# A change to a kernel

A Trainium2 kernel in raw Bass. Each change is traced through the code before it is run; then its result is given, and at the end why.

## The kernel

This version passes the check below. Parts that the changes do not touch are left out, as marked.

~~~python
from contextlib import ExitStack
import concourse.bass as bass
from concourse import mybir
F32 = mybir.dt.float32
F32R = mybir.dt.float32r
ALU = mybir.AluOpType
# ... lines 7 to 28 stand in the diff
        put(-0.5, "load_stack")
# ... lines 30 to 39 stand in the diff
        for j in range(2):
            put(1.3 + j, "v_turn", j)
            put(2.2 + j, "v_out", j)
        for st in (2, 3):
            put(6.6 + 2 * (st - 2), "mask_turn", st)
            put(7.6 + 2 * (st - 2), "mask_out", st)
    if g == 7 and more:
        put(-0.7, "load_mask")
        for st in (0, 1):
            put(14.6 + 4 * st, "mask_turn", st)
# ... lines 50 to 57 stand in the diff
            x = first + gap * d
# ... lines 59 to 76 stand in the diff
    if last and g == 5:
        put(3.5, "recip", 0)
    return [e for _, _, e in sorted(at, key=lambda x: (x[0], x[1]))]
def prologue():
    at = []
    for src in range(2):
        at += [("x_load", src, 0), ("x_load", src, 1)]
        for d in range(8):
            at.append(("x_turn", src, d))
            if d + 2 < 8:
                at.append(("x_load", src, d + 2))
            at += [("x_hi", src, d), ("x_lo", src, d)]
        if src == 0:
# ... lines 90 to 99 stand in the diff
                at += [("mask_turn", m - 5), ("mask_out", m - 5)]
            if m >= 7:
                at += [("p1", i) for i in range(4 * (m - 7), min(4 * (m - 6), 16))]
            if m == 10:
                at += [("shift_neg",), ("shift_turn",), ("shift_out",)]
    return at
def attention_kernel(nc, x, ctx, mask, wq, bq, wk, bk, wv, bv, wo, bo, gamma, beta, out):
    B, L, D = x.shape
    S = ctx.shape[1]
    KV = wk.shape[1]
    HD = 32
    NG = KV // HD
    GH = D // KV
    KD = D // P
    LT, ST = L // P, S // P
    SCALE = float(HD) ** -0.5
    EPS = 1e-6
    NB = B
    assert (L, S, GH * HD, NG, KD) == (512, 512, P, 8, 8)
    STEPS = [timeline(g, True, False) for g in range(NG)]
    LAST = [timeline(g, False, True) for g in range(NG)]
    FIRST = prologue()
# ... lines 122 to 133 left out
        for g, step in enumerate(steps):
# ... lines 135 to 146 left out
    def use0(t, key):
        return FIRST0.index(key) + 1 if isinstance(t, int) and t < 0 else 20 * (t + 1) + BODY0.index(key) + 1
# ... lines 149 to 153 left out
    with ExitStack() as stack:
        def sb(name, shape, dt, where=stack):
            return where.enter_context(nc.sbuf_tensor(name, shape, dt))
        def sem(name):
            return stack.enter_context(nc.semaphore(name))
        def dram(name, shape, dt):
            return nc.dram_tensor(name, shape, dt, kind="Internal").ap()
        q_hi_d = dram("q_hi_d", [NB * NG, P, L], F32)
        q_lo_d = dram("q_lo_d", [NB * NG, P, L], F32)
        k_hi_d = dram("k_hi_d", [NB * 2, P, S], F32)
        k_lo_d = dram("k_lo_d", [NB * 2, P, S], F32)
        o_d = dram("o_d", [NB * NG, P, L], F32)
        r_d = dram("r_d", [NB * NG, GH, L], F32)
        ri_d = dram("ri_d", [NB * NG, GH, L], F32)
        w_hi = sb("w_hi", [P, KD, D + 2 * KV], F32R)
        w_lo = sb("w_lo", [P, KD, D + 2 * KV], F32R)
        xT_hi = sb("xT_hi", [P, KD, L], F32R)
        xT_lo = sb("xT_lo", [P, KD, L], F32R)
        x_raw = sb("x_raw", [P, 2, L], F32)
        ident = sb("ident", [P, P], F32)
        ones = sb("ones", [P, HD], F32)
        bq_c = sb("bq_c", [P, NG], F32)
        bq_s = sb("bq_s", [P, NG], F32)
        bkv_c = sb("bkv_c", [P, 4], F32)
        eps_c = sb("eps_c", [P, 1], F32)
# ... lines 179 to 185 stand in the diff
                return sb(name, shape, dt, first_part)
            mask_l = sb1("mask_l", [P, LT, S], F32)
            mask_s = sb1("mask_s", [P, ST, L], F32)
            probs = sb1("probs", [P, 8, L], F32)
# ... lines 190 to 200 stand in the diff
        y_sb = sb("y_sb", [P, 2, D], F32)
        z_sb = sb("z_sb", [P, 2, D], F32)
        bo_b = sb("bo_b", [P, D], F32)
        gamma_b = sb("gamma_b", [P, D], F32)
        beta_b = sb("beta_b", [P, D], F32)
        stats = sb("stats", [P, 2, 6], F32)
        mean_var = sb("mean_var", [P, 2], F32)
        std = sb("std", [P, 1], F32)
        rstd = sb("rstd", [P, 1], F32)
        bank = [stack.enter_context(nc.psum_tensor(f"bank{i}", [P, 512], F32)) for i in range(8)]
        S1, S2, O_ps, R_ps, C = bank[0:2], bank[2:4], bank[4], bank[5], bank[6:8]
        Y = bank[0:4]
        consts_ready = sem("consts_ready")
        biases_in = sem("biases_in")
        bias_scaled = sem("bias_scaled")
        w_in = [sem(f"w_in{i}") for i in range(8)]
        w_hi_done, w_lo_done = sem("w_hi_done"), sem("w_lo_done")
# ... lines 218 to 225 stand in the diff
        p1_done, max_done = sem("p1_done"), sem("max_done")
        neg_hi, neg_lo = sem("neg_hi"), sem("neg_lo")
# ... lines 228 to 234 stand in the diff
        rows_in = sem("rows_in")
        o_in = [sem(f"o_in{i}") for i in range(4)]
        normed, on_hi, on_lo = sem("normed"), sem("on_hi"), sem("on_lo")
        res_in = [sem("res_in0"), sem("res_in1")]
        res_bo = sem("res_bo")
        y_full, y_added = sem("y_full"), sem("y_added")
# ... lines 241 to 257 stand in the diff
            for g in range(NG):
                for e in STEPS[g]:
                    do(0, g, e)
            with eng.Fori(1, NB - 1) as t:
                for g in range(NG):
                    for e in STEPS[g]:
                        do(t, g, e)
            for g in range(NG):
                for e in LAST[g]:
# ... lines 267 to 272 stand in the diff
            if d >= 2:
                return use_c(t, d % 2, ("x_turn", src, d - 2))
            if src == 1:
                return use_c(t, d % 2, ("x_turn", 0, d + 6))
            if isinstance(t, int) and t < 0:
                return 0
            return use_c(t - 1, d % 2, ("x_turn", 1, d + 6))
        def mask_use(t, st):
            if st < 2:
                return use1(t - 1, ("mask_turn", st))
            return use1(t, ("mask_turn", st))
        def w_place(n):
            return (n // 2, (n % 2) * 512) if n < 16 else (n - 16, D)
        def rows_of(a, part):
            cut = NG * (NB - 1)
            r = (a[0:cut] if part == 0 else a[cut:NG * NB]).rearrange("g h l -> (g h l)")
# ... lines 289 to 295 left out
        def _(sp):
# ... lines 297 to 302 left out
            for k, n in enumerate(order):
                if k >= 8:
                    sp.wait_ge(w_lo_done, k - 7)
                for cols, src in w_piece(n):
                    sp.dma_start(probs[:, k % 8, cols], src).then_inc(w_in[k % 8], 16)
                if k == 0:
                    with nc.allow_non_contiguous_dma(reason="bias columns, once"):
                        sp.dma_start(bq_c[:, :], bq.rearrange("(g p) -> p g", p=P)).then_inc(biases_in, 16)
                        sp.dma_start(bkv_c[:, 0:2], bk.rearrange("(g p) -> p g", p=P)).then_inc(biases_in, 16)
                        sp.dma_start(bkv_c[:, 2:4], bv.rearrange("(g p) -> p g", p=P)).then_inc(biases_in, 16)
            def do(t, g, e):
                kind = e[0]
                if kind == "x_load":
                    src, d = e[1], e[2]
                    before = use_of_turn(t, src, d)
                    wait(sp, c_full[d % 2], before)
                    dram_in = (ctx, x)[src][t + 1].rearrange("(a p) d -> p a d", p=P)[:, :, d * P:(d + 1) * P]
                    sp.dma_start(x_raw[:, d % 2, :].rearrange("p (a d) -> p a d", a=LT), dram_in)\
                      .then_inc(x_in[d % 2], 16)
                elif kind == "load_mask":
# ... lines 323 to 341 stand in the diff
                    k_hi, k_lo = (a[kr][k0:k0 + HD, :] for a in (k_hi_d, k_lo_d))
                    for i, (q, k) in enumerate(((q_hi, k_hi), (q_lo, k_hi), (q_hi, k_lo))):
                        sp.dma_start(k_stack[b][HD * i:HD * (i + 1), :].bitcast(F32), k).then_inc(stack_in, 16)
                        sp.dma_start(q_stack[b][HD * i:HD * (i + 1), :, :].bitcast(F32), q).then_inc(stack_in, 16)
                elif kind == "shift_out":
                    G = group(t, g) + 1
                    b = (g + 1) % 2
                    wait(sp, c_free[1], use1(t, ("shift_turn", g)))
# ... lines 350 to 357 stand in the diff
                        sp.wait_ge(wo_lo_done, n - 1)
# ... lines 359 to 375 stand in the diff
            sp.dma_start(beta_b[:, :], beta.rearrange("(a d) -> a d", a=1).broadcast_to([P, D])).then_inc(rows_in, 16)
            def load_o(b, g):
                n = NG * b + g
                wait(sp, on_lo, n - 3)
                sp.dma_start(o_raw[:, g % 4, :], o_d[n]).then_inc(o_in[g % 4], 16)
                for h in range(GH):
                    sp.dma_start(r_inv[HD * h:HD * (h + 1), g % 4, :],
                                 ri_d[n][h:h + 1, :].broadcast_to([HD, L])).then_inc(o_in[g % 4], 16)
            def load_res(b, lt):
                T = LT * b + lt
                wait(sp, y_added, 2 * (T - 1))
                sp.dma_start(x_res[:, lt % 2, :], x[b, lt * P:(lt + 1) * P, :]).then_inc(res_in[lt % 2], 16)
            def store(b, lt):
                T = LT * b + lt
                sp.wait_ge(z_done, T + 1)
                sp.dma_start(out[b, lt * P:(lt + 1) * P, :], z_sb[:, lt % 2, :]).then_inc(z_stored[lt % 2], 16)
            sp.wait_ge(ri_stored, 16)
            for g in range(NG):
                load_o(0, g)
                if g == 3:
                    load_res(0, 0)
                    load_res(0, 1)
# ... lines 398 to 417 stand in the diff
        def _(pool):
            nc.gpsimd.memset(ident[:, :], 0.0).then_inc(consts_ready, 1)
            nc.gpsimd.memset(ones[:, :], 1.0).then_inc(consts_ready, 1)
            nc.gpsimd.memset(eps_c[:, :], EPS).then_inc(consts_ready, 1)
            for i in range(2):
                pool.wait_ge(consts_ready, 3 + i)
                nc.gpsimd.memset(k_stack[i][96:98, :].bitcast(F32), 1.0).then_inc(consts_ready, 1)
# ... lines 425 to 430 stand in the diff
                nc.gpsimd.tensor_tensor(w_lo[:, k, c:c + 512], x_raw[:, n % 2, :],
                                        w_hi[:, k, c:c + 512].bitcast(F32), ALU.subtract).then_inc(wo_lo_done, 1)
            def lo(b, g, odd):
                n = NG * b + g
                _, d_lo = halves(odd)
                d_hi, _ = halves(odd)
                pool.wait_ge(on_hi, n + 1)
                nc.gpsimd.tensor_tensor(d_lo[:, g, :], o_raw[:, g % 4, :], d_hi[:, g, :].bitcast(F32),
                                        ALU.subtract).then_inc(on_lo, 1)
            def residual(b, lt):
                T = LT * b + lt
                pool.wait_ge(res_in[lt % 2], 16 * (2 * b + lt // 2 + 1))
                nc.gpsimd.tensor_tensor(x_res[:, lt % 2, :], x_res[:, lt % 2, :], bo_b[:, :], ALU.add)\
                  .then_inc(res_bo, 1)
# ... lines 445 to 447 left out
            def batch_rows(b, odd, more):
                for lt in range(LT):
                    residual(b, lt)
                    if more:
                        lo(b + 1, 2 * lt, 1 - odd)
                        lo(b + 1, 2 * lt + 1, 1 - odd)
            with pool.Fori(0, NB // 2 - 1) as p:
                batch_rows(2 * p, 0, True)
                batch_rows(2 * p + 1, 1, True)
            batch_rows(NB - 2, 0, True)
            batch_rows(NB - 1, 1, False)
        @block.scalar
        def _(act):
            order = list(range(16, 24)) + list(range(16))
            count = [0] * 8
            for k, n in enumerate(order):
                count[k % 8] += 32 if n >= 16 else 16
                act.wait_ge(w_in[k % 8], count[k % 8])
                d, c = w_place(n)
                nc.scalar.activation(w_hi[:, d, c:c + 512], probs[:, k % 8, :], ACT.Copy).then_inc(w_hi_done, 1)
            act.wait_ge(biases_in, 48)
            nc.scalar.mul(bq_s[:, :], bq_c[:, :], SCALE).then_inc(bias_scaled, 1)
            act.wait_ge(bias_scaled, 1)
            def do(t, g, e):
                kind = e[0]
# ... lines 473 to 497 stand in the diff
                    wait(act, pv_done, 4 * NG * t)
                    nc.scalar.activation(v_sb[:, :, j * P:(j + 1) * P],
                                         C[1][:, :].rearrange("p (s d) -> p s d", s=ST), ACT.Copy)\
                      .then_inc(c_free[1], 1)
                elif kind == "mask_out":
                    st = e[1]
                    act.wait_ge(c_full[1], use1(t, ("mask_turn", st)))
                    nt = t + 1 if g == 7 else t
                    wait(act, masked, 128 * nt - 16 + 4 * st + 4 if not (isinstance(nt, int) and nt == 0) else 0)
                    nc.scalar.activation(mask_s[:, st, :], C[1][:, :], ACT.Copy).then_inc(c_free[1], 1)
                elif kind == "shift_out":
                    G = group(t, g) + 1
                    act.wait_ge(c_full[1], use1(t, ("shift_turn", g)))
                    wait(act, shift_in, 32 * G)
                    nc.scalar.activation(shift_rows[:, :], C[1][0:32, 0:P], ACT.Copy).then_inc(c_free[1], 1)
                elif kind == "p2":
                    i = e[1]
# ... lines 515 to 536 stand in the diff
                act.wait_ge(normed, n + 1)
                wait(act, y_full, 8 * (b - 1) if not (isinstance(b, int) and b == 0) else 0)
                nc.scalar.activation(d_hi[:, g, :], o_raw[:, g % 4, :], ACT.Copy).then_inc(on_hi, 1)
            def root(b, lt):
                T = LT * b + lt
                act.wait_ge(y_mv, T + 1)
                nc.scalar.activation(std[:, :], mean_var[:, 1:2], ACT.Sqrt, bias=eps_c[:, :]).then_inc(y_std, 1)
            for g in range(NG):
                hi(0, g, 0)
            def batch_rows(b, odd, more):
                for lt in range(LT):
                    if more:
                        hi(b + 1, 2 * lt, 1 - odd)
                        hi(b + 1, 2 * lt + 1, 1 - odd)
                    root(b, lt)
            batch_rows(0, 0, True)
            batch_rows(1, 1, True)
            with act.Fori(1, NB // 2 - 1) as p:
                batch_rows(2 * p, 0, True)
                batch_rows(2 * p + 1, 1, True)
            batch_rows(NB - 2, 0, True)
            batch_rows(NB - 1, 1, False)
        @block.vector
        def _(dve):
            order = list(range(16, 24)) + list(range(16))
            for k, n in enumerate(order):
                dve.wait_ge(w_hi_done, k + 1)
                d, c = w_place(n)
                nc.vector.tensor_tensor(w_lo[:, d, c:c + 512], probs[:, k % 8, :],
                                        w_hi[:, d, c:c + 512].bitcast(F32), ALU.subtract).then_inc(w_lo_done, 1)
            def do(t, g, e):
# ... lines 568 to 589 stand in the diff
                                                   scale=1.0, scalar=LOWEST, op0=ALU.add, op1=ALU.max,
                                                   accum_out=row_max[:, i:i + 1]).then_inc(max_done, 1)
                elif kind == "shift_neg":
                    G = group(t, g) + 1
                    dve.wait_ge(max_done, 16 * (G + 1))
                    if not (isinstance(t, int) and t < 0):
                        pt, pg = (t, g - 1) if g > 0 else (t - 1, NG - 1)
                        dve.wait_ge(c_full[1], use1(pt, ("shift_turn", pg)))
                    nc.vector.tensor_scalar(shift[:, 0:16], row_max[:, :], -1.0, None, ALU.mult).then_inc(neg_hi, 1)
                    dve.wait_ge(neg_hi, G + 1)
                    nc.vector.scalar_tensor_tensor(out=shift[:, 16:32], in0=row_max[:, :], scalar=-1.0,
                                                   in1=shift[:, 0:16].bitcast(F32), op0=ALU.mult, op1=ALU.subtract)\
                      .then_inc(neg_lo, 1)
                elif kind == "p2":
                    i = e[1]
                    st = i // 4
                    n = 16 * group(t, g) + i
                    if g == 0 and i % 4 == 0:
                        dve.wait_ge(c_free[1], mask_use(t, st))
                    dve.wait_ge(p2_done, n + 1)
                    nc.vector.tensor_tensor(S2[i % 2][:, :], S2[i % 2][:, :], mask_s[:, st, :], ALU.add)\
                      .then_inc(masked, 1)
                elif kind == "recip":
                    dve.wait_ge(r_in, 16)
                    nc.vector.reciprocal(sums[:, 0:EARLY], sums[:, 0:EARLY]).then_inc(r_done, 1)
            walk(dve, do)
            dve.wait_ge(r_in, 32)
            nc.vector.reciprocal(sums[:, EARLY:], sums[:, EARLY:]).then_inc(r_done, 1)
# ... lines 618 to 624 left out
            def rows(b, lt):
# ... lines 626 to 628 left out
                for c in range(2):
                    dve.wait_ge(y_full, 2 * T + c + 1)
                    nc.vector.tensor_tensor(y_sb[:, i, c * 512:(c + 1) * 512], Y[2 * i + c][:, :],
                                            x_res[:, i, c * 512:(c + 1) * 512], ALU.add).then_inc(y_added, 1)
# ... lines 633 to 635 left out
                dve.wait_ge(wo_hi_done, 16)
# ... lines 637 to 639 left out
                wait(dve, z_stored[i], 16 * (2 * b + lt // 2))
                nc.vector.scalar_tensor_tensor(out=z_sb[:, i, :], in0=y_sb[:, i, :], scalar=mean_var[:, 0:1],
                                               in1=gamma_b[:, :], op0=ALU.subtract, op1=ALU.mult).then_inc(y_cen, 1)
# ... lines 643 to 646 left out
                nc.vector.scalar_tensor_tensor(out=z_sb[:, i, :], in0=z_sb[:, i, :], scalar=rstd[:, :],
                                               in1=beta_b[:, :], op0=ALU.mult, op1=ALU.add).then_inc(z_done, 1)
            def batch_rows(b, more):
                for lt in range(LT):
                    if more:
                        norm(b + 1, 2 * lt)
                        norm(b + 1, 2 * lt + 1)
                    rows(b, lt)
# ... lines 655 to 659 left out
        def _(pe):
            pe.wait_ge(consts_ready, 6)
            def do(t, g, e):
                kind = e[0]
                if kind == "x_turn":
                    src, d = e[1], e[2]
                    c = d % 2
                    n = use_c(t, c, ("x_turn", src, d))
                    pe.wait_ge(x_in[c], 16 * (8 * (t + 1) + 4 * src + d // 2 + 1))
                    wait(pe, c_free[c], n - 1)
                    for a in range(LT):
                        mm = nc.tensor.transpose(C[c][:, a * P:(a + 1) * P], x_raw[:, c, a * P:(a + 1) * P],
                                                 ident[:, :])
                    mm.then_inc(c_full[c], 1)
                elif kind == "mm":
                    m, a, b = e[1], e[2], e[3]
                    col = D + m * P if m < 4 else (m - 4) * P
                    if a == 0:
# ... lines 678 to 681 left out
                        wait(pe, c_free[0], use0(t, ("mm", m)) - 1)
                        if m in (0, 4):
                            for c in range(2):
                                pe.wait_ge(c_free[c], use_c(t, c, ("x_turn", m // 4, 6 + c)))
                    for n in range(a, b):
                        d, part = n // 3, n % 3
                        w = (w_lo, w_hi, w_hi)[part]
                        xx = (xT_hi, xT_lo, xT_hi)[part]
                        mm = nc.tensor.matmul(C[0][:, :], w[:, d, col:col + P], xx[:, d, :],
                                              start=(n == 0), stop=(n == 23))
                    if b == 24:
                        mm.then_inc(c_full[0], 1)
                elif kind == "v_turn":
                    j = e[1]
                    n = use1(t, e)
                    wait(pe, c_free[1], n - 1)
                    if j == 0:
                        pe.wait_ge(c_free[0], use0(t - 1, ("mm", 3)))
                    for s in range(ST):
                        mm = nc.tensor.transpose(C[1][:, s * P:(s + 1) * P], vT_sb[:, j, s * P:(s + 1) * P],
                                                 ident[:, :])
                    mm.then_inc(c_full[1], 1)
                elif kind == "mask_turn":
                    st = e[1]
                    n = use1(t, e)
                    wait(pe, c_free[1], n - 1)
                    if st == 0:
                        pe.wait_ge(mask_in, 16 * (t + 2))
                    for a in range(LT):
                        mm = nc.tensor.transpose(C[1][:, a * P:(a + 1) * P], mask_l[:, a, st * P:(st + 1) * P],
                                                 ident[:, :])
                    mm.then_inc(c_full[1], 1)
                elif kind == "shift_turn":
                    G = group(t, g) + 1
                    wait(pe, c_free[1], use1(t, ("shift_turn", g)) - 1)
                    pe.wait_ge(neg_lo, G + 1)
                    nc.tensor.transpose(C[1][0:32, 0:P], shift[:, :].bitcast(F32), ident[:, :])\
                      .then_inc(c_full[1], 1)
                elif kind == "p1":
                    i = e[1]
                    G = group(t, g) + 1
                    b = (g + 1) % 2
                    h, lt = i // 4, i % 4
                    if i == 0:
                        pe.wait_ge(stack_in, 96 * (G + 1))
                    wait(pe, max_done, 16 * G + i - 1)
                    nc.tensor.matmul(S1[i % 2][:, :], q_stack[b][0:96, h, lt * P:(lt + 1) * P], k_stack[b][0:96, :],
                                     start=True, stop=True).then_inc(p1_done, 1)
                elif kind == "p2":
                    i = e[1]
                    G = group(t, g)
                    b = g % 2
                    st, h = i // 4, i % 4
                    if i == 0:
                        pe.wait_ge(shift_in, 32 * (G + 1))
                    wait(pe, exp_done, 16 * G + i - 1)
                    nc.tensor.matmul(S2[i % 2][:, :], k_stack[b][0:98, st * P:(st + 1) * P], q_stack[b][0:98, h, :],
# ... lines 739 to 761 stand in the diff
                pe.wait_ge(on_lo, NG * (b + 1))
                for lt in range(LT):
                    T = LT * b + lt
                    i = lt % 2
                    for c in range(2):
                        if isinstance(b, int) and b == 0 and lt < 2:
                            pe.wait_ge(exp_done, 16 * NG * NB)
                            pe.wait_ge(max_done, 16 * NG * NB)
                        else:
                            pe.wait_ge(y_added, 2 * (T - 2) + c + 1)
                        for k in range(KD):
                            for n, (o, w) in enumerate(((d_hi, w_lo), (d_lo, w_hi), (d_hi, w_hi))):
                                mm = nc.tensor.matmul(Y[2 * i + c][:, :], o[:, k, lt * P:(lt + 1) * P],
                                                      w[:, k, c * 512:(c + 1) * 512],
                                                      start=(k == 0 and n == 0), stop=(k == KD - 1 and n == 2))
                        mm.then_inc(y_full, 1)
# ... lines 778 to 784 left out
def kernel(**inputs):
# ... lines 786 to 791 left out
    for name in _INS:
        a = _np.ascontiguousarray(inputs[name])
        arrays[f"in_{name}_dram"] = a
        args.append(nc.dram_tensor(f"in_{name}_dram", a.shape, _mybir.dt.from_np(a.dtype), kind="ExternalInput").ap())
    shape = inputs["x"].shape
    args.append(nc.dram_tensor("out_0_dram", shape, _mybir.dt.float32, kind="ExternalOutput").ap())
# ... lines 798 to 800 left out
~~~

## The check

Each version is built for the chip and then run in the instruction-level simulator with its race detector on. The run must end, and the outputs must be finite and agree with the reference within bounds. A version can fail by a data race, a semaphore race, a deadlock, NaN or inf, wrong values, a read of memory that it has not written, or a refusal by the build. The simulator fills memory that was never written with NaN and refuses most reads of bytes that still belong to an earlier tile.

## Change 1, to the kernel above

~~~diff
--- before.py
+++ after.py
@@ -7,22 +7,18 @@
 ACT = mybir.ActivationFunctionType
 P = 128
 LOWEST = -3.4028234e38
+HEAD, TAIL = 5, 7
+FILL = 8
 def timeline(g, project, last):
     at = []
     def put(pos, *entry):
         at.append((pos, len(at), entry))
     more = not (last and g == 7)
-    p2_at, p1_at = [], []
-    pos = 0
-    for _ in range(6):
-        p2_at.append(pos)
-        pos += 1
-    for n in range(21):
-        (p2_at if n % 4 == 3 else p1_at).append(pos)
-        pos += 1
-    for _ in range(5):
-        p2_at.append(pos)
-        pos += 1
+    mixed = 32 - HEAD - TAIL
+    inner = 16 - HEAD - TAIL
+    p2_at = list(range(HEAD)) + [HEAD + (mixed * (n + 1)) // (inner + 1) - 1 for n in range(inner)] + \
+        list(range(32 - TAIL, 32))
+    p1_at = [pos for pos in range(32) if pos not in p2_at]
     for i, x in enumerate(p2_at):
         put(x, "p2", i)
     if more:
@@ -30,10 +26,12 @@
         for i, x in enumerate(p1_at):
             put(x, "p1", i)
         put(p1_at[-1] + 0.4, "shift_neg")
-        put(29.5, "shift_turn")
-        put(30.5, "shift_out")
+        put(p2_at[-TAIL] + 0.6, "shift_turn")
+        put(p2_at[-TAIL + 1] + 0.6, "shift_out")
     put(p2_at[1] + 0.1, "pv_before")
-    put(p2_at[3] + 0.1, "out_group")
+    put(p2_at[2] + 0.1, "out_before")
+    put(p2_at[3] + 0.1, "sums_before")
+    put(p2_at[7] + 0.1, "sums_out_before")
     for st in range(3):
         put(p2_at[4 * st + 5] + 0.1, "pv", st)
     if g == 0:
@@ -50,8 +48,8 @@
             put(16.6 + 4 * st, "mask_out", st)
     if project and g in (0, 3):
         src = g // 3
-        first = 11.0 if g == 0 else 1.0
-        gap = (31.0 - first - 3) / 8
+        first = 11.0 if g == 0 else 3.0
+        gap = (31.0 - first - 1) / 8
         for d in range(2):
             put(-0.4, "x_load", src, d)
         for d in range(8):
@@ -59,18 +57,25 @@
             put(x, "x_turn", src, d)
             if d + 2 < 8:
                 put(x + 0.01, "x_load", src, d + 2)
-            put(x + 1.2, "x_hi", src, d)
-            put(x + 1.9, "x_lo", src, d)
+            put(x + 1.0, "x_hi", src, d)
+            put(x + 1.5, "x_lo", src, d)
     if project and g in (1, 2, 4, 5, 6, 7):
-        j0 = 2 * (g - 1) if g < 3 else 4 + 2 * (g - 4)
-        for a in range(2):
-            m = j0 + a
-            for n in range(12):
-                put(16 * a + n + 0.5, "mm", m, 2 * n, 2 * n + 2)
-            kind = "v_keep" if m in (2, 3) else "split"
-            put(16 * a + 12.7, kind, m)
-            if kind == "split":
-                put(16 * a + 14.2, "split_lo", m)
+        m = 2 * (g - 1) if g < 3 else 4 + 2 * (g - 4)
+        where = []
+        for pos in range(2, 32):
+            alone = pos < HEAD or pos >= 32 - TAIL
+            where += [pos + 0.5] * (2 if alone else 1)
+        where += [31.8] * FILL
+        where = sorted(where + where[HEAD:48])[:48] if len(where) < 48 else where[:24] + where[-24:]
+        for n in range(0, 48, 2):
+            put(where[n], "mm", m + n // 24, n % 24, n % 24 + 2)
+        put(where[23] + 0.7, "keep", m, 0)
+        put(where[23] + 1.4, "split", m, 0)
+    if g in (2, 3, 5, 6, 7, 0) and (project or g == 0):
+        m = {2: 1, 3: 3, 5: 5, 6: 7, 7: 9, 0: 11}[g]
+        back = 1 if g == 0 else 0
+        put(0.6, "keep", m, back)
+        put(1.2, "split", m, back)
     if last and g in (1, 2, 3, 4):
         for n in range(4):
             put(4.5 + 7 * n, "wo_hi_lo", 4 * (g - 1) + n)
@@ -90,10 +95,7 @@
             at.append(("load_mask",))
         for m in (range(4) if src == 0 else range(4, 12)):
             at.append(("mm", m, 0, 24))
-            if m in (2, 3):
-                at.append(("v_keep", m))
-            else:
-                at += [("split", m), ("split_lo", m)]
+            at += [("keep", m, 0), ("split", m, 0)]
             if m == 4:
                 at.append(("load_stack",))
             if m in (5, 6):
@@ -179,7 +181,9 @@
         row_max = sb("row_max", [P, 4 * GH], F32)
         shift = sb("shift", [P, 2 * 4 * GH], F32R)
         shift_rows = sb("shift_rows", [2 * 4 * GH, P], F32R)
-        sums = sb("sums", [P, NG * NB * GH * L // P], F32)
+        vT_sb = sb("vT_sb", [P, 2, S], F32)
+        sums = vT_sb[:, :, :].rearrange("p a s -> p (a s)")
+        assert NG * NB * GH * L // P == 2 * S
         EARLY = NG * (NB - 1) * GH * L // P
         with ExitStack() as first_part:
             def sb1(name, shape, dt):
@@ -190,11 +194,10 @@
             q_stack = [sb1(f"q_stack{i}", [98, GH, L], F32R) for i in range(2)]
             k_stack = [sb1(f"k_stack{i}", [98, S], F32R) for i in range(2)]
             v_sb = sb1("v_sb", [P, ST, KV], F32)
-            vT_sb = sb1("vT_sb", [P, 2, S], F32)
+            part = sb1("part", [P, L], F32)
             part_hi = sb1("part_hi", [P, L], F32R)
-            part_lo = sb1("part_lo", [P, L], F32R)
-            o_sb = sb1("o_sb", [P, L], F32)
-            r_sb = sb1("r_sb", [P, L], F32)
+            acc = sb1("acc", [P, GH, L], F32)
+            out_sb = sb1("out_sb", [P, L], F32)
         o_raw = sb("o_raw", [P, 4, L], F32)
         r_inv = sb("r_inv", [P, 4, L], F32)
         x_res = sb("x_res", [P, 2, D], F32)
@@ -218,8 +221,8 @@
         x_in = [sem("x_in0"), sem("x_in1")]
         c_full = [sem("c_full0"), sem("c_full1")]
         c_free = [sem("c_free0"), sem("c_free1")]
-        hi_done = sem("hi_done")
-        biased = sem("biased")
+        x_hi_done = sem("x_hi_done")
+        part_hi_done, part_lo_done = sem("part_hi_done"), sem("part_lo_done")
         qk_stored = sem("qk_stored")
         mask_in = sem("mask_in")
         stack_in = sem("stack_in")
@@ -228,7 +231,8 @@
         shift_in = sem("shift_in")
         p2_done, masked, exp_done = sem("p2_done"), sem("masked"), sem("exp_done")
         pv_done = sem("pv_done")
-        o_out, o_stored = sem("o_out"), sem("o_stored")
+        acc_done, sum_done = sem("acc_done"), sem("sum_done")
+        o_out, r_out, out_stored = sem("o_out"), sem("r_out"), sem("out_stored")
         wo_in = [sem("wo_in0"), sem("wo_in1")]
         wo_hi_done, wo_lo_done = sem("wo_hi_done"), sem("wo_lo_done")
         r_in, r_done, ri_stored = sem("r_in"), sem("r_done"), sem("ri_stored")
@@ -241,17 +245,18 @@
         y_stat, y_mv, y_std, y_rstd, y_cen = (sem(n) for n in ("y_stat", "y_mv", "y_std", "y_rstd", "y_cen"))
         z_done = sem("z_done")
         z_stored = [sem("z_stored0"), sem("z_stored1")]
-        HI_PER_BATCH = 16 + 2 + 8
-        HI_ORDER = [e for e in FIRST if e[0] in ("x_hi", "split")]
-        assert HI_ORDER == [e for step in STEPS for e in step if e[0] in ("x_hi", "split")]
-        SPLITS = [e[1] for e in HI_ORDER if e[0] == "split"]
-        def hi_no(t, e):
-            return HI_PER_BATCH * (t + 1) + HI_ORDER.index(e) + 1
+        SPLITS = [0, 1, 4, 5, 6, 7, 8, 9, 10, 11]
+        def x_hi_no(t, src, d):
+            return 2 * KD * (t + 1) + KD * src + d + 1
         def split_no(t, m):
             return 10 * (t + 1) + SPLITS.index(m) + 1
         def wait(eng, s, value):
             if not (isinstance(value, int) and value <= 0):
                 eng.wait_ge(s, value)
+        def counted_ahead(eng, *values):
+            for v in values:
+                if not isinstance(v, int):
+                    eng.lower_val(v)
         def walk(eng, do):
             for e in FIRST:
                 do(-1, NG - 1, e)
@@ -267,6 +272,10 @@
                     do(NB - 1, g, e)
         def group(t, g):
             return NG * t + g
+        def first(t, g):
+            return isinstance(t, int) and t == 0 and g == 0
+        def made_before(t, e):
+            return isinstance(t, int) and t == 0 and e[2] == 1
         def use_c(t, c, key):
             return use0(t, key) if c == 0 else use1(t, key)
         def use_of_turn(t, src, d):
@@ -323,19 +332,21 @@
                     wait(sp, max_done, 128 * (t + 1))
                     sp.dma_start(mask_l[:, :, :], mask[t + 1, 0].rearrange("(a p) s -> p a s", p=P))\
                       .then_inc(mask_in, 16)
-                elif kind == "split_lo":
-                    m = e[1]
-                    wait(sp, c_free[0], use0(t, ("mm", m)))
+                elif kind == "split" and e[1] not in (2, 3) and not made_before(t, e):
+                    m, nt = e[1], t - e[2]
+                    sp.wait_ge(part_lo_done, split_no(nt, m))
                     hi_dst, lo_dst = (k_hi_d, k_lo_d) if m < 2 else (q_hi_d, q_lo_d)
-                    row = 2 * (t + 1) + m if m < 2 else NG * (t + 1) + m - 4
+                    row = 2 * (nt + 1) + m if m < 2 else NG * (nt + 1) + m - 4
                     sp.dma_start(hi_dst[row], part_hi[:, :].bitcast(F32)).then_inc(qk_stored, 16)
-                    sp.dma_start(lo_dst[row], part_lo[:, :].bitcast(F32)).then_inc(qk_stored, 16)
+                    sp.dma_start(lo_dst[row], part[:, :]).then_inc(qk_stored, 16)
                 elif kind == "load_stack":
                     G = group(t, g) + 1
                     b = (g + 1) % 2
-                    wait(sp, p2_done, 16 * (G - 1))
                     nt, ng = (t, g + 1) if g + 1 < NG else (t + 1, 0)
-                    wait(sp, qk_stored, 32 * split_no(nt - 1, 4 + ng))
+                    counts = 16 * (G - 1), 32 * split_no(nt - 1, 4 + ng)
+                    counted_ahead(sp, *counts)
+                    wait(sp, p2_done, counts[0])
+                    wait(sp, qk_stored, counts[1])
                     q_hi, q_lo = (a[G].rearrange("(h d) l -> d h l", h=GH) for a in (q_hi_d, q_lo_d))
                     kr = 2 * nt + ng // 4
                     k0 = HD * (ng % 4)
@@ -350,8 +361,10 @@
                     for r in range(2):
                         sp.dma_start(q_stack[b][96 + r:97 + r, :, :].bitcast(F32),
                                      shift_rows[16 * r:16 * (r + 1), :].bitcast(F32)).then_inc(shift_in, 16)
-                elif kind == "out_group" and not (isinstance(t, int) and t == 0 and g == 0):
-                    store_group(group(t, g) - 1)
+                elif kind == "out_before" and not first(t, g):
+                    store_o(group(t, g) - 1)
+                elif kind == "sums_out_before" and not first(t, g):
+                    store_r(group(t, g) - 1)
                 elif kind == "wo_hi_lo":
                     n = e[1]
                     if n >= 2:
@@ -359,17 +372,20 @@
                     sp.dma_start(x_raw[:, n % 2, :], wo[(n // 2) * P:(n // 2 + 1) * P,
                                                         (n % 2) * 512:(n % 2 + 1) * 512]).then_inc(wo_in[n % 2], 16)
                 elif kind == "recip":
-                    sp.wait_ge(o_stored, 32 * NG * (NB - 1))
+                    sp.wait_ge(out_stored, 32 * NG * (NB - 1))
                     sp.dma_start(sums[:, 0:EARLY], rows_of(r_d, 0)).then_inc(r_in, 16)
                     sp.wait_ge(r_done, 1)
                     sp.dma_start(rows_of(ri_d, 0), sums[:, 0:EARLY]).then_inc(ri_stored, 16)
-            def store_group(G):
-                sp.wait_ge(o_out, 2 * (G + 1))
-                sp.dma_start(o_d[G], o_sb[:, :]).then_inc(o_stored, 16)
-                sp.dma_start(r_d[G], r_sb[0:P:HD, :]).then_inc(o_stored, 16)
+            def store_o(G):
+                sp.wait_ge(o_out, G + 1)
+                sp.dma_start(o_d[G], out_sb[:, :]).then_inc(out_stored, 16)
+            def store_r(G):
+                sp.wait_ge(r_out, G + 1)
+                sp.dma_start(r_d[G], out_sb[0:P:HD, :]).then_inc(out_stored, 16)
             walk(sp, do)
-            store_group(NB * NG - 1)
-            sp.wait_ge(o_stored, 32 * NG * NB)
+            store_o(NB * NG - 1)
+            store_r(NB * NG - 1)
+            sp.wait_ge(out_stored, 32 * NG * NB)
             sp.dma_start(sums[:, EARLY:], rows_of(r_d, 1)).then_inc(r_in, 16)
             sp.dma_start(bo_b[:, :], bo.rearrange("(a d) -> a d", a=1).broadcast_to([P, D])).then_inc(rows_in, 16)
             sp.dma_start(gamma_b[:, :], gamma.rearrange("(a d) -> a d", a=1).broadcast_to([P, D])).then_inc(rows_in, 16)
@@ -398,20 +414,26 @@
             sp.wait_ge(r_done, 2)
             sp.dma_start(rows_of(ri_d, 1), sums[:, EARLY:]).then_inc(ri_stored, 16)
             sp.wait_ge(ri_stored, 32)
-            def batch_rows(b, more):
+            load_o(1, 0)
+            load_o(1, 1)
+            def batch_rows(b, more, further):
                 for lt in range(LT):
-                    if more:
-                        load_o(b + 1, 2 * lt)
-                        load_o(b + 1, 2 * lt + 1)
+                    if lt < 3 and more:
+                        load_o(b + 1, 2 * lt + 2)
+                        load_o(b + 1, 2 * lt + 3)
+                    if lt == 3 and further:
+                        load_o(b + 2, 0)
+                        load_o(b + 2, 1)
                     store(b, lt)
-                    if lt + 2 < LT:
+                    if lt >= 2 and more:
+                        load_res(b + 1, lt - 2)
+                    elif lt < 2:
                         load_res(b, lt + 2)
-                    elif more:
-                        load_res(b + 1, lt - 2)
-            batch_rows(0, True)
-            with sp.Fori(1, NB - 1) as b:
-                batch_rows(b, True)
-            batch_rows(NB - 1, False)
+            batch_rows(0, True, True)
+            with sp.Fori(1, NB - 2) as b:
+                batch_rows(b, True, True)
+            batch_rows(NB - 2, True, False)
+            batch_rows(NB - 1, False, False)
             sp.wait_ge(z_stored[0], 16 * 2 * NB)
             sp.wait_ge(z_stored[1], 16 * 2 * NB)
         @block.gpsimd
@@ -425,6 +447,24 @@
             pool.wait_ge(consts_ready, 5)
             nc.gpsimd.affine_select(out=ident[:, :], in_=ident[:, :], compare_op=ALU.not_equal, fill=1.0, base=0,
                                     pattern=[[-1, P]], channel_multiplier=1).then_inc(consts_ready, 1)
+            def do(t, g, e):
+                kind = e[0]
+                if kind == "split" and e[1] not in (2, 3) and not made_before(t, e):
+                    pool.wait_ge(part_hi_done, split_no(t - e[2], e[1]))
+                    nc.gpsimd.tensor_tensor(part[:, :], part[:, :], part_hi[:, :].bitcast(F32), ALU.subtract)\
+                      .then_inc(part_lo_done, 1)
+                elif kind == "p2" and e[1] >= 4:
+                    i = e[1]
+                    G = group(t, g)
+                    st, h = i // 4, i % 4
+                    if st == 1 and h == 0:
+                        wait(pool, sum_done, G)
+                    if st >= 2:
+                        pool.wait_ge(acc_done, 12 * G + 4 * (st - 2) + h + 1)
+                    pool.wait_ge(exp_done, 16 * G + i + 1)
+                    nc.gpsimd.tensor_tensor(acc[:, h, :], probs[:, h, :] if st == 1 else acc[:, h, :],
+                                            probs[:, 4 * (st % 2) + h, :], ALU.add).then_inc(acc_done, 1)
+            walk(pool, do)
             for n in range(16):
                 pool.wait_ge(wo_hi_done, n + 1)
                 k, c = n // 2, (n % 2) * 512
@@ -473,25 +513,21 @@
                 if kind == "x_hi":
                     src, d = e[1], e[2]
                     act.wait_ge(c_full[d % 2], use_c(t, d % 2, ("x_turn", src, d)))
-                    nc.scalar.activation(xT_hi[:, d, :], C[d % 2][:, :], ACT.Copy).then_inc(hi_done, 1)
-                elif kind == "split":
-                    m = e[1]
-                    act.wait_ge(c_full[0], use0(t, ("mm", m)))
-                    n = split_no(t, m)
-                    if m < 2:
-                        nc.scalar.activation(C[0][:, :], C[0][:, :], ACT.Identity, bias=bkv_c[:, m:m + 1])\
-                          .then_inc(biased, 1)
+                    nc.scalar.activation(xT_hi[:, d, :], C[d % 2][:, :], ACT.Copy).then_inc(x_hi_done, 1)
+                elif kind == "keep" and not made_before(t, e):
+                    m, nt = e[1], t - e[2]
+                    act.wait_ge(c_full[0], use0(nt, ("mm", m)))
+                    if m in (2, 3):
+                        nc.scalar.activation(vT_sb[:, m - 2, :], C[0][:, :], ACT.Identity, bias=bkv_c[:, m:m + 1])\
+                          .then_inc(c_free[0], 1)
                     else:
-                        nc.scalar.activation(C[0][:, :], C[0][:, :], ACT.Identity, scale=SCALE,
-                                             bias=bq_s[:, m - 4:m - 3]).then_inc(biased, 1)
-                    act.wait_ge(biased, n)
-                    wait(act, qk_stored, 32 * (n - 1))
-                    nc.scalar.activation(part_hi[:, :], C[0][:, :], ACT.Copy).then_inc(hi_done, 1)
-                elif kind == "v_keep":
-                    m = e[1]
-                    act.wait_ge(c_full[0], use0(t, ("mm", m)))
-                    nc.scalar.activation(vT_sb[:, m - 2, :], C[0][:, :], ACT.Identity, bias=bkv_c[:, m:m + 1])\
-                      .then_inc(c_free[0], 1)
+                        wait(act, qk_stored, 32 * (split_no(nt, m) - 1))
+                        scale, bias = (1.0, bkv_c[:, m:m + 1]) if m < 2 else (SCALE, bq_s[:, m - 4:m - 3])
+                        nc.scalar.activation(part[:, :], C[0][:, :], ACT.Identity, scale=scale, bias=bias)\
+                          .then_inc(c_free[0], 1)
+                elif kind == "split" and e[1] not in (2, 3) and not made_before(t, e):
+                    act.wait_ge(c_free[0], use0(t - e[2], ("mm", e[1])))
+                    nc.scalar.activation(part_hi[:, :], part[:, :], ACT.Copy).then_inc(part_hi_done, 1)
                 elif kind == "v_out":
                     j = e[1]
                     act.wait_ge(c_full[1], use1(t, ("v_turn", j)))
@@ -515,22 +551,30 @@
                     n = 16 * group(t, g) + i
                     act.wait_ge(masked, n + 1)
                     wait(act, pv_done, 4 * group(t, g) + i // 4 - 1)
+                    st, h = i // 4, i % 4
+                    wait(act, acc_done, 12 * group(t, g) + (h - 7, h - 3, h + 1, h + 1)[st])
                     nc.scalar.activation(probs[:, i % 8, :], S2[i % 2][:, :], ACT.Exp).then_inc(exp_done, 1)
-                elif kind == "out_group" and not (isinstance(t, int) and t == 0 and g == 0):
-                    out_group(group(t, g) - 1)
+                elif kind == "out_before" and not first(t, g):
+                    out_o(group(t, g) - 1)
+                elif kind == "sums_out_before" and not first(t, g):
+                    out_r(group(t, g) - 1)
                 elif kind == "wo_hi_lo":
                     n = e[1]
                     act.wait_ge(wo_in[n % 2], 16 * (n // 2 + 1))
                     k, c = n // 2, (n % 2) * 512
                     act.wait_ge(c_full[0], 20 * NB)
                     nc.scalar.activation(w_hi[:, k, c:c + 512], x_raw[:, n % 2, :], ACT.Copy).then_inc(wo_hi_done, 1)
-            def out_group(G):
+            def out_o(G):
                 act.wait_ge(pv_done, 4 * (G + 1))
-                wait(act, o_stored, 32 * G)
-                nc.scalar.activation(o_sb[:, :], O_ps[:, :], ACT.Copy).then_inc(o_out, 1)
-                nc.scalar.activation(r_sb[:, :], R_ps[:, :], ACT.Copy).then_inc(o_out, 1)
+                wait(act, out_stored, 32 * G)
+                nc.scalar.activation(out_sb[:, :], O_ps[:, :], ACT.Copy).then_inc(o_out, 1)
+            def out_r(G):
+                act.wait_ge(sum_done, G + 1)
+                act.wait_ge(out_stored, 32 * G + 16)
+                nc.scalar.activation(out_sb[:, :], R_ps[:, :], ACT.Copy).then_inc(r_out, 1)
             walk(act, do)
-            out_group(NB * NG - 1)
+            out_o(NB * NG - 1)
+            out_r(NB * NG - 1)
             def hi(b, g, odd):
                 n = NG * b + g
                 d_hi, _ = halves(odd)
@@ -568,22 +612,16 @@
                 kind = e[0]
                 if kind == "x_lo":
                     src, d = e[1], e[2]
-                    dve.wait_ge(hi_done, hi_no(t, ("x_hi", src, d)))
+                    dve.wait_ge(x_hi_done, x_hi_no(t, src, d))
                     nc.vector.tensor_tensor(xT_lo[:, d, :], C[d % 2][:, :], xT_hi[:, d, :].bitcast(F32),
                                             ALU.subtract).then_inc(c_free[d % 2], 1)
-                elif kind == "split_lo":
-                    m = e[1]
-                    dve.wait_ge(hi_done, hi_no(t, ("split", m)))
-                    nc.vector.tensor_tensor(part_lo[:, :], C[0][:, :], part_hi[:, :].bitcast(F32),
-                                            ALU.subtract).then_inc(c_free[0], 1)
                 elif kind == "p1":
                     i = e[1]
                     n = 16 * (group(t, g) + 1) + i
                     h, lt = i // 4, i % 4
                     if i == 0:
                         dve.wait_ge(mask_in, 16 * (t + 2) if g == 7 else 16 * (t + 1))
-                    if not isinstance(n, int):
-                        dve.lower_val(n + 1)
+                    counted_ahead(dve, n + 1)
                     dve.wait_ge(w_hi_done, 24)
                     dve.wait_ge(p1_done, n + 1)
                     nc.vector.tensor_tensor_reduce(out=S1[i % 2][:, :], in0=S1[i % 2][:, :], in1=mask_l[:, lt, :],
@@ -739,23 +777,30 @@
                                      start=True, stop=True).then_inc(p2_done, 1)
                 elif kind == "pv":
                     pv(t, group(t, g), g, e[1])
-                elif kind == "pv_before" and not (isinstance(t, int) and t == 0 and g == 0):
+                elif kind == "sums_before" and not first(t, g):
+                    sums_over_keys(group(t, g) - 1)
+                elif kind == "pv_before" and not first(t, g):
                     pv(t, group(t, g) - 1, (g - 1) % NG, 3)
             def pv(t, G, g, st):
                 pe.wait_ge(exp_done, 16 * G + 4 * st + 4)
                 if st == 0:
-                    wait(pe, o_out, 2 * G)
+                    wait(pe, o_out, G)
                     if g == 0:
                         pe.wait_ge(c_free[1], use1(t, ("v_turn", 1)))
                 for h in range(GH):
                     mm = nc.tensor.matmul(O_ps[HD * h:HD * (h + 1), :], v_sb[:, st, HD * g:HD * (g + 1)],
                                           probs[:, 4 * (st % 2) + h, :], start=(st == 0), stop=(st == ST - 1))
+                mm.then_inc(pv_done, 1)
+            def sums_over_keys(G):
+                pe.wait_ge(acc_done, 12 * (G + 1))
+                wait(pe, r_out, G)
                 for h in range(GH):
-                    mm = nc.tensor.matmul(R_ps[HD * h:HD * (h + 1), :], ones[:, :], probs[:, 4 * (st % 2) + h, :],
-                                          start=(st == 0), stop=(st == ST - 1))
-                mm.then_inc(pv_done, 1)
+                    mm = nc.tensor.matmul(R_ps[HD * h:HD * (h + 1), :], ones[:, :], acc[:, h, :],
+                                          start=True, stop=True)
+                mm.then_inc(sum_done, 1)
             walk(pe, do)
             pv(NB - 1, NB * NG - 1, NG - 1, 3)
+            sums_over_keys(NB * NG - 1)
             pe.wait_ge(wo_lo_done, 16)
             def batch_rows(b, odd):
                 d_hi, d_lo = halves(odd)
~~~

### Trace

1. The diff, in order.
- `timeline`: new `p2_at`/`p1_at`, moved shift events, and `out_group` split into `out_before`, `sums_before` and `sums_out_before`.
- `timeline`: new x_turn spacing, `mm` spread over a step, `keep`/`split` with a `back` index; the prologue follows.
- Buffers: `sums` becomes a view of `vT_sb`. `part`, `acc` and `out_sb` replace `part_lo`, `o_sb` and `r_sb`.
- Semaphores: `x_hi_done`, `part_hi_done`, `part_lo_done`, `acc_done`, `sum_done`, `r_out`, `out_stored`.
- SP: the split stores, `load_stack` counts, `store_o`/`store_r`, and the order of tail loads.
- Pool: a `do` with the low-part subtract and key-block sums, then `walk(pool, do)`.
- ACT: `keep`, `split`, an added wait before Exp, `out_o`/`out_r`. DVE: `split_lo` is gone. PE: `sums_over_keys` on R_ps.

2. Positions. With HEAD 5 and TAIL 7, `mixed` is 20 and `inner` is 4. So `p2_at` is 0..4, 8, 12, 16, 20, 25..31, and `p1_at` holds the other 16 places, ending at 24. `where` has 6 + 20 + 14 + 8 = 48 entries, so each of the two m values gets 12 events of two matmuls, covering n 0..23. `where[23]` is 22.5, so keep m falls at 23.2, ahead of the next m's first matmuls at 23.5. The second m ends at 31.8 and is kept at 0.6 of the next step. The order is consistent.

3. Does `keep` overwrite `part` while it is still being stored? ACT waits `32 * (split_no(nt, m) - 1)` on `qk_stored`, which is every earlier pair of stores. Pool waits `part_hi_done` before its in-place subtract, and SP waits `part_lo_done` before both stores. For m = 11 at t = 0, `made_before` skips ACT, Pool and SP alike, the prologue having done it. This closes.

4. Can Exp overwrite `probs` before Pool has added it? Pool makes 12 additions a group, number 4(st-1)+h+1. Slot h at st 0 was last read by number 5+h of the group before, which is 12G+h-7. Slot 4+h at st 1 gives 12G+h-3, and st 2 and 3 need 12G+h+1. The tuple `(h - 7, h - 3, h + 1, h + 1)` matches all four. `acc` is restarted only after `sum_done` reaches G. The counts agree.

5. Does `out_sb` serve two stores safely? `out_o(G)` waits 32G, `store_o` adds 16, `out_r` waits 32G+16, and `store_r` adds 16. Only one transfer is outstanding at a time, so the full increment means landed data, as the Trainium skill's DMA page states. R_ps is reused only after `r_out` reaches G.

6. Does `sums` clobber a live `vT_sb`? The last readers are the v_turns in group 0 of the last batch. The `recip` load comes at group 5, after SP has waited on `o_out` for later groups, whose pv follows those v_turns on PE. The size assert needs 128·NB = 1024, so NB = 8; the input sizes are left out, so this cannot be confirmed from the printed lines.

7. Pool's new neighbours need a look. Before the change, after `affine_select`, Pool went straight to `for n in range(16): pool.wait_ge(wo_hi_done, n + 1)`, whose subtract increments `wo_lo_done`. Now `walk(pool, do)` stands between them. That walk covers FIRST, every step and all of LAST, and Pool's `do` handles only `split` and `p2` with `e[1] >= 4`. It has no branch for `wo_hi_lo`.
Who needs `wo_lo_done` during the walk? SP does, in its `wo_hi_lo` branch: `if n >= 2:` then `sp.wait_ge(wo_lo_done, n - 1)`.

8. By hand in LAST, group 1: `put(4.5 + 7 * n, "wo_hi_lo", 4 * (g - 1) + n)` gives n = 0 at 4.5, n = 1 at 11.5, n = 2 at 18.5, n = 3 at 25.5. For n = 0 and 1, SP loads `x_raw` with no such wait, and ACT raises `wo_hi_done` to 2. At n = 2 SP waits for `wo_lo_done >= 1`. The only printed increment of it is in Pool's loop after the walk, so it stays 0 until Pool finishes LAST.
ACT meets n = 2 at 18.5 too: `act.wait_ge(wo_in[n % 2], 16 * (n // 2 + 1))` asks `wo_in[0]` for 32, but SP has issued only n = 0 there, so it holds 16. ACT stops before Exp i = 8 at position 20.
Pool, in the same group, has done at most i = 4..7 and waits for `exp_done` at 16G+9. That Exp sits behind ACT's stopped instruction.

9. Could Pool reach the subtract another way? Its instruction stream is in program order, and the walk's next item needs ACT. ACT needs SP's load n = 2, SP needs Pool's subtract n = 0, and Pool has the walk first. The cycle is SP → Pool → ACT → SP. Even were ACT ahead, SP would never reach group 1's `shift_out` at 26.6, so group 2's p2 would lack its `shift_in` count. `walk(dve, do)` supplies no `wo_lo_done` either; DVE's set-up loop raises `w_lo_done`, a different semaphore.

10. Other places, briefly. `load_stack` asks for `split_no(nt - 1, 4 + ng)`, stored at least one load earlier on SP; the tightest, ng = 7, needs m = 11, split in group 0, and is loaded in group 6. The tail `load_o` for batch 1 starts after `ri_stored` 32. Neither is reached before step 8's stop.

11. Weighing. The handover of `part`, `probs`, `acc` and `out_sb` is counted correctly. The fault is the place of the 16-piece Wo subtract behind Pool's whole walk, while SP inside its own walk waits for its first result. It depends on no timing and occurs on every schedule, in group 1 of the last batch. The size assert is the only earlier doubt, and nothing printed contradicts it. The forecast is a deadlock.

Verdict before the run: it deadlocks (chance of passing: 3 in 100).

### Result

The version deadlocked.

~~~text
DeadlockException: Deadlock detected!
simulate(): machine quiescent with 45 timeline(s) still parked — deadlock:
  core 0 I-12651: parked on SemWait { wait: SyncWait { sync_type: semaphore, id: 132, ant_name: Some("exp_done"), wait_mode: sem_ge_imm, wait_value: Some(921), wait_reg: None }, receive_overhead_ns: 29 }
  core 0 I-2586: parked on SemWait { wait: SyncWait { sync_type: semaphore, id: 132, ant_name: Some("exp_done"), wait_mode: sem_ge_imm, wait_value: Some(921), wait_reg: None }, receive_overhead_ns: 35 }
  core 0 I-5364: parked on SemWait { wait: SyncWait { sync_type: semaphore, id: 139, ant_name: Some("wo_in0"), wait_mode: sem_ge_imm, wait_value: Some(32), wait_reg: None }, receive_overhead_ns: 4 }
[cut]
~~~

## Trying a fix

Steps 7 to 9 found this fault. In the message, `exp_done` at 921 matches Pool's 16G + i + 1 for G = 57 and i = 8, which is group 1 of the last batch, and `wo_in0` at 32 is ACT's wait for piece n = 2.

~~~diff
--- before.py
+++ after.py
@@ -465,10 +465,11 @@
                     nc.gpsimd.tensor_tensor(acc[:, h, :], probs[:, h, :] if st == 1 else acc[:, h, :],
                                             probs[:, 4 * (st % 2) + h, :], ALU.add).then_inc(acc_done, 1)
+                elif kind == "wo_hi_lo":
+                    n = e[1]
+                    pool.wait_ge(wo_hi_done, n + 1)
+                    k, c = n // 2, (n % 2) * 512
+                    nc.gpsimd.tensor_tensor(w_lo[:, k, c:c + 512], x_raw[:, n % 2, :],
+                                            w_hi[:, k, c:c + 512].bitcast(F32), ALU.subtract).then_inc(wo_lo_done, 1)
             walk(pool, do)
-            for n in range(16):
-                pool.wait_ge(wo_hi_done, n + 1)
-                k, c = n // 2, (n % 2) * 512
-                nc.gpsimd.tensor_tensor(w_lo[:, k, c:c + 512], x_raw[:, n % 2, :],
-                                        w_hi[:, k, c:c + 512].bitcast(F32), ALU.subtract).then_inc(wo_lo_done, 1)
             def lo(b, g, odd):
                 n = NG * b + g
~~~

Pool now subtracts piece n at its own place in the walk. SP's load n needs only subtract n - 2, ACT needs that load, and Pool needs ACT's piece n, so every wait points backwards or within one event. All 16 pieces still come once and in order, and no buffer grows. The new risk is Pool holding back a key-block addition. A second fault in the tail loads or in reused memory, which the stop hid, is the larger doubt. Chance of passing: 85 in 100.

The patched version passed the check.

The run bears out that the deadlock goes once piece n's subtract stands inside Pool's walk. The patch cures the fault: all 16 pieces are still made, now in turn. It gives up only Pool's freedom to run its key-block additions ahead of a Wo piece. A `wo_hi_lo` branch in DVE's `do` would be another place (not run). The try ties `exp_done` 921 to Pool, and it is parked twice; PE's p2 i = 10 fits too. The patched version was not run on a chip.

## Why change 1 failed

The rule follows from the code: an engine issues its stream in order, so an increment written after a whole walk cannot serve a wait that another engine meets inside that walk when the first engine's walk itself needs work that lies behind that wait. The kernel before the change held the same Pool loop, but no walk stood before it, and Pool was free to subtract as soon as ACT had rounded a piece. The same waits stand in a chip's program, so a chip would hang too (not run).

The trace in hindsight. The forecast was right; steps 7 to 9 decided it, and the patched version passed with the subtract inside the walk. Step 10 is false in "the tightest, ng = 7": m = 11 is split in group 0 at 1.2 and loaded at the start of group 6. Within the steps the closest is ng = 0: m = 4 is split in group 4 at 23.9 and loaded at the start of group 7. The prologue is closer still: there SP's stores of m = 4 stand directly before `load_stack`, so "at least one load earlier" is false there. Both still close, since `load_stack` waits on `qk_stored` for stores that SP has already issued. Step 10's "Neither is reached before step 8's stop" is also false for `load_stack`: SP reaches it in the prologue and at the start of every group before the stop, and only the tail `load_o` lies after it. Step 6 left NB open, since the input sizes are not printed; group 57 is group 1 of the last of eight batches, and the run got past that assert.

To carry over. When an engine that had only a trailing loop is given a walk through the whole schedule, check whether another engine waits, inside that same walk, for an increment that the trailing loop makes, and whether the new walk needs anything that comes after that wait.
